# A change to a kernel

A Trainium2 kernel in Tile for eight cores. Each change is traced through the code before it is run; then its result is given, and at the end why.

## The inputs

From the reference program:

~~~python
kernel_name = 'mk_flamingo_gated_d1_seqx_r4_d8b72b'
~~~

The reference program's inputs, by name, type and shape, before any split over the cores:

~~~text
x: bfloat16 [8, 512, 256]
ctx_1024: bfloat16 [8, 1024, 256]
g_xattn: bfloat16 [1]
g_ffn: bfloat16 [1]
L0_xattn_cos: bfloat16 [1024, 32]
L0_xattn_sin: bfloat16 [1024, 32]
L0_xattn_ln_lat_g: bfloat16 [256]
L0_xattn_ln_lat_b: bfloat16 [256]
L0_xattn_ln_ctx_g: bfloat16 [256]
L0_xattn_ln_ctx_b: bfloat16 [256]
L0_xattn_Wq: bfloat16 [256, 1024]
L0_xattn_Wkv: bfloat16 [256, 2048]
L0_xattn_Wo: bfloat16 [1024, 256]
L0_xattn_bo: bfloat16 [256]
L0_ffn_router_w: bfloat16 [64, 256]
L0_ffn_correction_bias: bfloat16 [64]
L0_ffn_up_w: bfloat16 [64, 256, 128]
L0_ffn_down_w: bfloat16 [64, 128, 256]
L0_ffn_shared_up_w: bfloat16 [256, 512]
L0_ffn_shared_down_w: bfloat16 [512, 256]
~~~

## The kernel

This version passes the check below.

~~~python
from contextlib import ExitStack
import concourse.bass as bass
import concourse.tile as tile
from concourse import mybir
from concourse.masks import make_identity
F32 = mybir.dt.float32
BF = mybir.dt.bfloat16
ACT = mybir.ActivationFunctionType
ALU = mybir.AluOpType
AX = mybir.AxisListType
PSUM = bass.MemoryType.PSUM
DRAM = bass.MemoryType.DRAM
CLIP = 11.0
E_LO = 2.789468092868925e-10
R_MAX_BITS = 0x49742400
EPS = 1e-5
def input_shard_spec():
    b = ("core_a", "core_b", "hbm")
    return {"x": (b, None, None), "ctx_1024": (b, None, None)}
def run(tc, ins, outs, safe, fxp):
    nc = tc.nc
    V, S, G, T, SY = nc.vector, nc.scalar, nc.gpsimd, nc.tensor, nc.sync
    out = outs[0]
    def after(ins_, dep):
        tc.add_manual_dep(ins_.ins, dep.ins.name,
                          mybir.DependencyInfo(mybir.DependencyClass.Sync, mybir.DependencyReason.DATA),
                          reason="pace the load")
    es = ExitStack()
    con = es.enter_context(tc.tile_pool(name="con", bufs=1))
    pp = es.enter_context(tc.tile_pool(name="pp", bufs=2, space=PSUM))
    dr = es.enter_context(tc.tile_pool(name="dr", bufs=1, space=DRAM))
    eb = ExitStack()
    pb = eb.enter_context(tc.tile_pool(name="pb", bufs=1, side="right"))
    wb = eb.enter_context(tc.tile_pool(name="wb", bufs=2, side="right"))
    ea = ExitStack()
    pa = ea.enter_context(tc.tile_pool(name="pa", bufs=1))
    wa = ea.enter_context(tc.tile_pool(name="wa", bufs=2))
    idf = con.tile([128, 128], F32, name="idf")
    idb = con.tile([128, 128], BF, name="idb")
    make_identity(nc, idf[:])
    G.tensor_copy(idb[:], idf[:])
    mhalf = con.tile([128, 4], F32, name="mhalf")
    V.memset(mhalf[:], -0.5)
    warm = con.tile([128, 2], F32, name="warm")
    S.activation(warm[:], mhalf[:, 0:2], ACT.Exp)
    kT = pb.tile([128, 8, 1024], BF, name="kT")
    zw = kT[:, 0, 0:512]
    V.memset(zw, 0.0)
    sgn = con.tile([128, 1], F32, name="sgn")
    for r in range(4):
        V.memset(sgn[r * 32:(r + 1) * 32, :], -1.0 if r % 2 == 0 else 1.0)
    ctx = pa.tile([128, 8, 256], BF, name="ctx")
    x = pa.tile([128, 4, 256], BF, name="x")
    wkv = pa.tile([128, 2, 2048], BF, name="wkv")
    wq = pb.tile([128, 2, 1024], BF, name="wq")
    wo = con.tile([128, 8, 256], BF, name="wo")
    cs = pa.tile([128, 2, 8, 32], BF, name="cs")
    lnp = pa.tile([128, 4, 2], BF, name="lnp")
    gts = con.tile([128, 2], BF, name="gts")
    bo = pa.tile([128, 256], BF, name="bo")
    rw = con.tile([64, 256], BF, name="rw")
    cbias = con.tile([128, 64], BF, name="cbias")
    upw = con.tile([128, 64, 2, 128], BF, name="upw")
    dnw = con.tile([128, 64, 256], BF, name="dnw")
    suw = con.tile([128, 2, 512], BF, name="suw")
    sdw = con.tile([128, 4, 256], BF, name="sdw")
    cin = ins["ctx_1024"][0, :, :].rearrange("(p i) d -> p i d", i=8)
    for c in range(4):
        SY.dma_start(out=ctx[:, 2 * c:2 * c + 2, :], in_=cin[:, 2 * c:2 * c + 2, :])
    S.dma_start(out=cs[:, 0], in_=ins["L0_xattn_cos"][:, :].rearrange("(p i) d -> p i d", i=8))
    S.dma_start(out=cs[:, 1], in_=ins["L0_xattn_sin"][:, :].rearrange("(p i) d -> p i d", i=8))
    S.dma_start(out=x[:], in_=ins["x"][0, :, :].rearrange("(p i) d -> p i d", i=4))
    for j, nm in enumerate(("ln_ctx_g", "ln_ctx_b", "ln_lat_g", "ln_lat_b")):
        G.dma_start(out=lnp[:, j, :], in_=ins["L0_xattn_" + nm][:].rearrange("(p h) -> p h", h=2))
    wkvv = ins["L0_xattn_Wkv"][:, :].rearrange("(p h) c -> p h c", h=2)
    wqv = ins["L0_xattn_Wq"][:, :].rearrange("(p h) c -> p h c", h=2)
    SY.dma_start(out=wkv[:, :, 0:512], in_=wkvv[:, :, 0:512])
    SY.dma_start(out=wq[:, :, 0:512], in_=wqv[:, :, 0:512])
    SY.dma_start(out=wkv[:, :, 1024:1536], in_=wkvv[:, :, 1024:1536])
    SY.dma_start(out=wkv[:, :, 512:1024], in_=wkvv[:, :, 512:1024])
    SY.dma_start(out=wkv[:, :, 1536:2048], in_=wkvv[:, :, 1536:2048])
    SY.dma_start(out=wq[:, :, 512:1024], in_=wqv[:, :, 512:1024])
    SY.dma_start(out=gts[:, 0:1], in_=ins["g_xattn"][None, :].to_broadcast([128, 1]))
    SY.dma_start(out=gts[:, 1:2], in_=ins["g_ffn"][None, :].to_broadcast([128, 1]))
    SY.dma_start(out=bo[:], in_=ins["L0_xattn_bo"][None, :].to_broadcast([128, 256]))
    def late_loads():
        SY.dma_start(out=cbias[:], in_=ins["L0_ffn_correction_bias"][None, :].to_broadcast([128, 64]))
        SY.dma_start(out=rw[:], in_=ins["L0_ffn_router_w"][:, :])
        SY.dma_start(out=wo[:], in_=ins["L0_xattn_Wo"][:, :].rearrange("(k p) c -> p k c", p=128))
        SY.dma_start(out=suw[:], in_=ins["L0_ffn_shared_up_w"][:, :].rearrange("(p h) c -> p h c", h=2))
        SY.dma_start(out=sdw[:], in_=ins["L0_ffn_shared_down_w"][:, :].rearrange("(k p) c -> p k c", p=128))
    def load_experts(c, dep):
        e0 = c * 8
        a = G.dma_start(out=upw[:, e0:e0 + 8],
                        in_=ins["L0_ffn_up_w"][e0:e0 + 8].rearrange("e (p h) c -> p e h c", h=2))
        b = G.dma_start(out=dnw[:, e0:e0 + 8], in_=ins["L0_ffn_down_w"][e0:e0 + 8].rearrange("e p c -> p e c"))
        after(a, dep)
        after(b, dep)
    from concourse.mybir import EngineType as ET
    es.enter_context(tc.manual_schedule(engines={ET.PE, ET.Activation, ET.DVE}))
    def ln_stats(pool, src, tiles, nm):
        n = len(tiles)
        st = pool.tile([128, n, 6], F32, name=nm + "st")
        mv = pool.tile([128, n, 2], F32, name=nm + "mv")
        for k, i in enumerate(tiles):
            V.bn_stats(st[:, k, :], src[:, i, :])
        for k in range(n):
            V.bn_aggr(mv[:, k, :], st[:, k, :])
        return mv
    ln32 = pa.tile([128, 4, 2], F32, name="ln32")
    chat = pa.tile([128, 8, 256], BF, name="chat")
    ctxT = pa.tile([128, 2, 1024], BF, name="ctxT")
    latT = pb.tile([128, 2, 512], BF, name="latT")
    cs4 = pa.tile([128, 2, 8, 4, 32], BF, name="cs4")
    for c in range(2):
        S.copy(cs4[:, c], cs[:, c].unsqueeze(2).to_broadcast([128, 8, 4, 32]))
    csT = pa.tile([128, 2, 1024], BF, name="csT")
    def cs_half(c, half):
        pt = pp.tile([128, 512], BF, name="pt", tag="gen")
        for i in range(4):
            T.transpose(pt[:, i * 128:(i + 1) * 128], cs4[:, c, half * 4 + i].rearrange("p r d -> p (r d)"), idb[:])
        dst = csT[:, c, half * 512:(half + 1) * 512]
        if c == 0:
            S.copy(dst, pt[:])
        else:
            V.tensor_scalar(dst, pt[:], sgn[:, 0:1], None, ALU.mult)
    lst = {}
    def stats(q):
        mv = ln_stats(pa, ctx, (2 * q, 2 * q + 1), f"c{q}")
        ve = pa.tile([128, 2], F32, name=f"cve{q}")
        V.tensor_scalar(ve[:], mv[:, :, 1], EPS, None, ALU.add)
        rs = pa.tile([128, 2], F32, name=f"crs{q}")
        G.tensor_tensor(rs[:], ve[:], mhalf[:, 0:2], ALU.pow)
        lst[q] = (mv, rs)
    def hat(q):
        mv, rs = lst[q]
        for k in range(2):
            i = 2 * q + k
            V.tensor_scalar(chat[:, i, :], ctx[:, i, :], mv[:, k, 0:1], rs[:, k:k + 1], ALU.subtract, ALU.mult)
    def ctx_tr(q):
        pt = pp.tile([128, 2, 256], BF, name="pt", tag="gen")
        for h in range(2):
            for k in range(2):
                T.transpose(pt[:, h, k * 128:(k + 1) * 128], chat[:, 2 * q + k, h::2], idb[:])
        for h in range(2):
            S.activation(ctxT[:, h, q * 256:(q + 1) * 256], pt[:, h, :], ACT.Identity,
                         bias=ln32[:, 1, h:h + 1], scale=ln32[:, 0, h:h + 1])
    xst = {}
    def x_stats():
        mv = ln_stats(pa, x, range(4), "x")
        ve = pa.tile([128, 4], F32, name="xve")
        V.tensor_scalar(ve[:], mv[:, :, 1], 1.0 + EPS, EPS * EPS, ALU.mult, ALU.add)
        rs = pa.tile([128, 4], F32, name="xrs")
        G.tensor_tensor(rs[:], ve[:], mhalf[:], ALU.pow)
        xst[0] = (mv, rs)
    xhat = pa.tile([128, 4, 256], BF, name="xhat")
    def x_hat():
        mv, rs = xst[0]
        for i in range(4):
            V.tensor_scalar(xhat[:, i, :], x[:, i, :], mv[:, i, 0:1], rs[:, i:i + 1], ALU.subtract, ALU.mult)
    def lat_half(h):
        pt = pp.tile([128, 512], BF, name="pt", tag="gen")
        for i in range(4):
            T.transpose(pt[:, i * 128:(i + 1) * 128], xhat[:, i, h::2], idb[:])
        if h == 0:
            S.activation(latT[:, h, :], pt[:], ACT.Identity, bias=ln32[:, 3, h:h + 1], scale=ln32[:, 2, h:h + 1])
        else:
            V.tensor_scalar(latT[:, h, :], pt[:], ln32[:, 2, h:h + 1], ln32[:, 3, h:h + 1], ALU.mult, ALU.add)
    th = con.tile([128, 2], F32, name="th")
    vv = pb.tile([128, 8, 16, 65], BF, name="vv")
    G.memset(vv[:, :, :, 64:65], 1.0)
    qT = pb.tile([128, 8, 512], BF, name="qT")
    attnT = [con.tile([128, 8, 256], BF, name=f"attnT{i}") for i in range(2)]
    po_, rot = {}, [0]
    def ptile(nm):
        rot[0] += 1
        if not po_ and rot[0] % 3 == 0:
            return pp.tile([128, 512], F32, name=nm, tag="y", bufs=1)
        return pp.tile([128, 512], F32, name=nm, tag="gen")
    def vpiece(c, st):
        pv = ptile("pv")
        for h in range(2):
            T.matmul(pv[:], ctxT[:, h, st * 128:(st + 1) * 128], wkv[:, h, 1024 + c * 512:1024 + (c + 1) * 512],
                     start=(h == 0), stop=(h == 1))
        dst = vv[:, st, c * 8:(c + 1) * 8, 0:64]
        s_ = pv[:].rearrange("p (a b) -> p a b", b=64)
        if st % 2 == 0:
            S.copy(dst, s_)
        else:
            V.tensor_copy(dst, s_)
    krs = {}
    def kpiece(p, c):
        if c == 0:
            krs[p] = wa.tile([128, 1024], BF, name="kr")
        kr = krs[p]
        pk = ptile("pk")
        for h in range(2):
            T.matmul(pk[:], wkv[:, h, p * 128:(p + 1) * 128], ctxT[:, h, c * 512:(c + 1) * 512],
                     start=(h == 0), stop=(h == 1))
        S.copy(kr[:, c * 512:(c + 1) * 512], pk[:])
        if c == 1:
            ks = wa.tile([128, 1024], BF, name="ks")
            krs[p] = (kr, ks)
            for b in range(4):
                o = b ^ 1
                (SY if b % 2 == 0 else G).dma_start(out=ks[b * 32:(b + 1) * 32, :], in_=kr[o * 32:(o + 1) * 32, :])
    def qpiece(p, hf):
        pq = ptile("pq") if hf == 0 else pp.tile([128, 512], F32, name="pq", tag="gen")
        n0 = hf * 256
        for h in range(2):
            T.matmul(pq[:, 0:256], wq[:, h, p * 128:(p + 1) * 128], latT[:, h, n0:n0 + 256], start=(h == 0), stop=(h == 1))
        V.tensor_copy(qT[:, p, n0:n0 + 256], pq[:, 0:256])
    def rope1(p):
        t1 = wa.tile([128, 1024], BF, name="t1")
        dep = V.tensor_tensor(t1[:], krs[p][0][:], csT[:, 0, :], ALU.mult)
        if p >= 2:
            load_experts(p - 2, dep)
        krs[p] = (t1, krs[p][1])
    def rope2(p):
        t1, ks = krs[p]
        t2 = wa.tile([128, 1024], BF, name="t2")
        V.tensor_tensor(t2[:], ks[:], csT[:, 1, :], ALU.mult)
        krs[p] = (t1, t2)
    def rope3(p):
        t1, t2 = krs.pop(p)
        V.tensor_tensor(kT[:, p, :], t1[:], t2[:], ALU.add)
    rcs = con.tile([128, 2, 8, 2, 2, 1], F32, name="rcs")
    pe_, pc_, av_, at_ = {}, {}, {}, {}
    def dec(g):
        return g // 32, (g // 4) % 8, g % 4
    def qk(g):
        hf, p, u = dec(g)
        sc = pp.tile([128, 2, 2, 256], F32, name="sc", tag="sc")
        for s2 in range(2):
            st = 2 * u + s2
            for hh in range(2):
                a = hh * 64
                T.matmul(sc[:, hh, s2, :], kT[a:a + 64, p, st * 128:(st + 1) * 128],
                         qT[a:a + 64, p, hf * 256:hf * 256 + 256], start=True, stop=True)
        pe = wb.tile([128, 2, 2, 256], BF, name="pe", bufs=3)
        S.activation(pe[:], sc[:], ACT.Exp, bias=-CLIP, scale=0.125)
        pe_[g] = pe
    def clip(g):
        pc = wb.tile([128, 2, 2, 256], BF, name="pc", bufs=4)
        V.tensor_scalar(pc[:], pe_.pop(g)[:], 1.0, E_LO, ALU.min, ALU.max)
        pc_[g] = pc
    def avm(g):
        hf, p, u = dec(g)
        if u == 0:
            av_[0] = pp.tile([128, 2, 2, 65], F32, name="av", tag="av", bufs=1)
        av, pc = av_[0], pc_.pop(g)
        for s2 in range(2):
            for hh in range(2):
                for nt in range(2):
                    T.matmul(av[:, hh, nt, :], pc[:, hh, s2, nt * 128:(nt + 1) * 128],
                             vv[:, 2 * u + s2, 2 * p + hh, :], start=(u + s2 + hh + nt == 0),
                             stop=(u == 3 and s2 == 1), skip_group_check=True)
        if u == 3:
            rc = rcs[:, hf, p]
            V.reciprocal(rc, av[:, :, :, 64:65])
            attn = wb.tile([128, 2, 2, 64], BF, name="attn")
            V.tensor_tensor(attn[:].rearrange("p n h d -> p h n d"), av[:, :, :, 0:64],
                            rc.to_broadcast([128, 2, 2, 64]), ALU.mult)
            at_[g] = attn
    def fin(g):
        hf, p, u = dec(g)
        attn = at_.pop(g)
        pt = pp.tile([128, 256], BF, name="pta", tag="gen")
        for nt in range(2):
            T.transpose(pt[:, nt * 128:(nt + 1) * 128], attn[:, nt].rearrange("p h d -> p (h d)"), idb[:])
        V.tensor_copy(attnT[hf][:, p, :], pt[:])
    def wo_acc(hf, p):
        if p == 0:
            po_[hf] = pp.tile([128, 2, 256], F32, name="po", tag="y", bufs=1)
        for nt in range(2):
            T.matmul(po_[hf][:, nt, :], attnT[hf][:, p, nt * 128:(nt + 1) * 128], wo[:, p, :],
                     start=(p + nt == 0), stop=(p == 7), skip_group_check=True)
    def exact(hf):
        for p in range(8):
            attn = wb.tile([128, 2, 2, 64], BF, name="attn")
            for hh in range(2):
                a = hh * 64
                for nt in range(2):
                    n0 = hf * 256 + nt * 128
                    sc = pp.tile([128, 2, 512], F32, name="sc", tag="sc")
                    for c in range(2):
                        T.matmul(sc[:, c, :], qT[a:a + 64, p, n0:n0 + 128], kT[a:a + 64, p, c * 512:(c + 1) * 512],
                                 start=True, stop=True)
                    sc1 = sc[:].rearrange("p a b -> p (a b)")
                    cl = wb.tile([128, 1024], F32, name="cl", bufs=1)
                    V.tensor_scalar(cl[:], sc1, 8.0 * CLIP, -8.0 * CLIP, ALU.min, ALU.max)
                    nm = wb.tile([128, 1], F32, name="nm")
                    V.tensor_reduce(nm[:], cl[:], AX.X, ALU.max)
                    V.tensor_scalar(nm[:], nm[:], -0.125, None, ALU.mult)
                    pe = wb.tile([128, 1024], BF, name="pe")
                    S.activation(pe[:], cl[:], ACT.Exp, bias=nm[:, 0:1], scale=0.125)
                    pt = pp.tile([128, 1024], BF, name="pt", tag="gen")
                    for st in range(8):
                        T.transpose(pt[:, st * 128:(st + 1) * 128], pe[:, st * 128:(st + 1) * 128], idb[:])
                    pc = wb.tile([128, 1024], BF, name="pc")
                    V.tensor_copy(pc[:], pt[:])
                    av = pp.tile([128, 65], F32, name="av", tag="av", bufs=1)
                    for st in range(8):
                        T.matmul(av[:], pc[:, st * 128:(st + 1) * 128], vv[:, st, 2 * p + hh, :],
                                 start=(st == 0), stop=(st == 7))
                    rr = wb.tile([128, 1], F32, name="rr")
                    V.reciprocal(rr[:], av[:, 64:65])
                    V.tensor_scalar(attn[:, nt, hh, :], av[:, 0:64], rr[:, 0:1], None, ALU.mult)
            at_[hf * 32 + p * 4] = attn
            fin(hf * 32 + p * 4)
            wo_acc(hf, p)
    def spin(n):
        pz = pp.tile([128, 512], F32, name="pz", tag="av", bufs=1)
        for _ in range(n):
            T.matmul(pz[:], zw[:, 0:128], zw, start=True, stop=True)
    spin(9)
    S.copy(ln32[:, 0:2], lnp[:, 0:2])
    stats(0)
    stats(1)
    hat(0)
    ctx_tr(0)
    cs_half(0, 0)
    spin(1)
    stats(2)
    hat(1)
    ctx_tr(1)
    cs_half(0, 1)
    kpiece(0, 0)
    stats(3)
    hat(2)
    spin(1)
    ctx_tr(2)
    hat(3)
    ctx_tr(3)
    spin(2)
    kpiece(0, 1)
    x_stats()
    S.copy(ln32[:, 2:4], lnp[:, 2:4])
    x_hat()
    cs_half(1, 0)
    cs_half(1, 1)
    rope1(0)
    lat_half(0)
    lat_half(1)
    qpiece(0, 0)
    kpiece(1, 0)
    kpiece(1, 1)
    rope2(0)
    rope3(0)
    vpiece(0, 0)
    vpiece(0, 1)
    late_loads()
    S.activation(th[:], gts[:], ACT.Tanh)
    xb = con.tile([128, 4, 256], F32, name="xb")
    def make_xb():
        tbo = pa.tile([128, 256], F32, name="tbo", tag="tbo")
        V.tensor_scalar(tbo[:], bo[:], th[:, 0:1], None, ALU.mult)
        dep = V.tensor_tensor(xb[:], x[:], tbo[:].unsqueeze(1).to_broadcast([128, 4, 256]), ALU.add)
        load_experts(6, dep)
        load_experts(7, dep)
    fills = {}
    def put(slot, *fs):
        fills.setdefault(slot, []).extend(fs)
    lates = {}
    def late(slot, *fs):
        lates.setdefault(slot, []).extend(fs)
    put(0, lambda: vpiece(0, 2))
    late(0, lambda: rope1(1))
    late(1, lambda: rope2(1))
    late(2, lambda: rope3(1))
    put(1, lambda: vpiece(0, 3), lambda: kpiece(2, 0))
    put(2, lambda: vpiece(0, 4), lambda: kpiece(2, 1), lambda: qpiece(1, 0))
    late(3, lambda: rope1(2))
    late(5, lambda: rope2(2))
    late(6, lambda: rope3(2))
    put(3, lambda: vpiece(0, 5))
    put(4, lambda: vpiece(0, 6))
    put(5, lambda: vpiece(0, 7), lambda: qpiece(2, 0))
    for p in range(3, 8):
        put(4 * p - 9, lambda p=p: kpiece(p, 0))
        put(4 * p - 8, lambda p=p: kpiece(p, 1))
        put(4 * p - 6, lambda p=p: qpiece(p, 0))
        late(6 if p == 3 else 4 * p - 7, lambda p=p: rope1(p))
        late(4 * p - 5, lambda p=p: rope2(p))
        late(4 * p - 4, lambda p=p: rope3(p))
    for i, s0 in enumerate((6, 9, 10, 13, 14, 17, 18, 21)):
        put(s0, lambda i=i: vpiece(1, i))
    for p in range(8):
        put(27 + 4 * p, lambda p=p: qpiece(p, 1))
    late(27, make_xb)
    rT = con.tile([128, 2, 64], F32, name="rT")
    rwf = pa.tile([64, 256], F32, name="rwf", tag="tbo")
    def make_rT():
        pt = pp.tile([128, 2, 64], F32, name="ptr", tag="gen")
        for h in range(2):
            T.transpose(pt[:, h, :], rwf[:, h::2], idf[0:64, 0:64])
        V.tensor_copy(rT[:], pt[:])
    late(24, lambda: V.tensor_copy(rwf[:], rw[:]))
    put(26, make_rT)
    x1 = con.tile([128, 4, 256], F32, name="x1")
    xTb = [con.tile([128, 2, 256], BF, name=f"xTb{i}") for i in range(2)]
    cBs = {}
    def trans(hf, pool, pf):
        mv1 = pf.tile([128, 2, 2], F32, name=f"mv1{hf}")
        st1 = pf.tile([128, 2, 6], F32, name=f"st1{hf}")
        vt = pf.tile([128, 2], F32, name=f"vt{hf}")
        frs = pf.tile([128, 2], F32, name=f"frs{hf}")
        def x1_(nt):
            V.scalar_tensor_tensor(x1[:, 2 * hf + nt, :], po_[hf][:, nt, :], th[:, 0:1], xb[:, 2 * hf + nt, :],
                                   ALU.mult, ALU.add)
        def bn_(nt):
            V.bn_stats(st1[:, nt, :], x1[:, 2 * hf + nt, :])
        x1_(0)
        x1_(1)
        yield
        bn_(0)
        bn_(1)
        V.bn_aggr(mv1[:, 0, :], st1[:, 0, :])
        V.bn_aggr(mv1[:, 1, :], st1[:, 1, :])
        V.tensor_scalar(vt[:], mv1[:, :, 1], EPS, None, ALU.add)
        G.tensor_tensor(frs[:], vt[:], mhalf[:, 0:2], ALU.pow)
        yield
        xn = pf.tile([128, 2, 256], F32, name="xn", tag="xn")
        for i in range(2):
            V.tensor_scalar(xn[:, i, :], x1[:, 2 * hf + i, :], mv1[:, i, 0:1], frs[:, i:i + 1],
                            ALU.subtract, ALU.mult)
        yield
        yield
        xTf = pf.tile([128, 2, 256], F32, name="xTf", tag="xTf")
        pt = pp.tile([128, 2, 256], F32, name="ptf", tag="gen")
        for h in range(2):
            for i in range(2):
                T.transpose(pt[:, h, i * 128:(i + 1) * 128], xn[:, i, h::2], idf[:])
        yield
        S.copy(xTf[:], pt[:])
        V.tensor_copy(xTb[hf][:], pt[:])
        yield
        yield
        plg = pp.tile([128, 2, 64], F32, name="plg", tag="gen")
        for i in range(2):
            for h in range(2):
                T.matmul(plg[:, i, :], xTf[:, h, i * 128:(i + 1) * 128], rT[:, h, :], start=(h == 0), stop=(h == 1))
        tl = lambda n, *sh, dt=F32: pf.tile([128, *sh], dt, name=n, tag="r_" + n)
        sco = tl("sco", 2, 64)
        S.activation(sco[:], plg[:], ACT.Exp, scale=-1.0)
        yield
        sfc = tl("sfc", 2, 64)
        V.tensor_scalar(sco[:], sco[:], 1.0, None, ALU.add)
        V.reciprocal(sco[:, 0, :], sco[:, 0, :])
        yield
        V.reciprocal(sco[:, 1, :], sco[:, 1, :])
        V.tensor_tensor(sfc[:], sco[:], cbias[:].unsqueeze(1).to_broadcast([128, 2, 64]), ALU.add)
        yield
        a = sfc[:].rearrange("p i (g e) -> p (i g) e", e=8)
        t8 = tl("t8", 16, 8)
        for k in range(16):
            V.max(t8[:, k, :], a[:, k, :])
            if k % 8 == 7:
                yield
        gs = tl("gs", 2, 8)
        V.tensor_tensor(gs[:].rearrange("p i g -> p (i g)"), t8[:, :, 0], t8[:, :, 1], ALU.add)
        g8 = tl("g8", 2, 8)
        for i in range(2):
            V.max(g8[:, i, :], gs[:, i, :])
        gm = tl("gm", 2, 8)
        V.tensor_tensor(gm[:], gs[:], g8[:, :, 3:4].to_broadcast([128, 2, 8]), ALU.is_ge)
        yield
        msk = tl("msk", 2, 64)
        V.tensor_tensor(msk[:].rearrange("p i (g e) -> p (i g) e", e=8), a,
                        gm[:].rearrange("p i g -> p (i g)").unsqueeze(2).to_broadcast([128, 16, 8]), ALU.mult)
        m8, rp = tl("m8", 2, 8), tl("rep", 2, 64)
        for i in range(2):
            V.max(m8[:, i, :], msk[:, i, :])
        yield
        for i in range(2):
            V.match_replace(rp[:, i, :], m8[:, i, :], msk[:, i, :], -1e30)
        w = tl("w", 2, 64)
        V.tensor_tensor(w[:], rp[:], msk[:], ALU.is_lt)
        yield
        V.tensor_tensor(w[:], w[:], sco[:], ALU.mult)
        ws = tl("ws", 2)
        V.tensor_reduce(ws[:], w[:], AX.X, ALU.add)
        yield
        V.tensor_scalar(ws[:], ws[:], 1e-20, 0.4, ALU.add, ALU.mult)
        wr = tl("wr", 2, 1)
        V.reciprocal(wr[:, :, 0], ws[:])
        cmb = tl("cmb", 2, 64, dt=BF)
        V.tensor_tensor(cmb[:], w[:], wr[:].to_broadcast([128, 2, 64]), ALU.mult)
        yield
        if hf == 1:
            yield
        pc = pp.tile([64, 256], BF, name="pcT", tag="gen")
        for i in range(2):
            T.transpose(pc[:, i * 128:(i + 1) * 128], cmb[:, i, :], idb[:])
        yield
        cT = con.tile([64, 256], BF, name="cT")
        V.tensor_copy(cT[:], pc[:])
        cd = dr.tile([64, 256], BF, name=f"cd{hf}")
        SY.dma_start(out=cd[:], in_=cT[:])
        cB = pool.tile([128, 64, 256], BF, name=f"cB{hf}")
        cBs[hf] = cB
        for c in range(8):
            SY.dma_start(out=cB[:, c * 8:(c + 1) * 8, :],
                         in_=cd[c * 8:(c + 1) * 8, :].unsqueeze(0).to_broadcast([128, 8, 256]))
    NE = 68
    pools = {}
    class Ffn:
        def __init__(self, t0, nt, steps, ytag, lag):
            self.t0, self.nt, self.blocks, self.lag = t0, nt, steps, lag
            self.y, self.ytag = None, ytag
            self.j = 0
            self.hs, self.qs = {}, {}
        def up(self, j):
            bl, tag, pool = self.blocks[j]
            work = pools[pool]
            n, hf, N = len(bl), self.t0 // 2, self.nt * 128
            n0 = (self.t0 % 2) * 128
            sc = pp.tile([128, n, N], F32, name="u", tag=tag)
            for k, b in enumerate(bl):
                for h in range(2):
                    wt = suw[:, h, b * 128:(b + 1) * 128] if b < 4 else upw[:, b - 4, h, :]
                    T.matmul(sc[:, k, :], wt, xTb[hf][:, h, n0:n0 + N], start=(h == 0), stop=(h == 1))
            r = work.tile([128, n, N], BF, name="r")
            S.activation(r[:], sc[:], ACT.Relu)
            if bl[-1] < 4:
                hh = work.tile([128, n, N], BF, name="hh")
                V.tensor_tensor(hh[:], r[:], r[:], ALU.mult)
                self.hs[j] = hh
            else:
                q = work.tile([128, n, N], BF, name="q")
                if hf == 0 and pool == "f" and j % 2:
                    S.activation(q[:], r[:], ACT.Square)
                else:
                    V.tensor_tensor(q[:], r[:], r[:], ALU.mult)
                self.qs[j] = q
        def mul(self, j):
            if j not in self.qs:
                return
            bl, tag, pool = self.blocks[j]
            n, hf, N = len(bl), self.t0 // 2, self.nt * 128
            n0 = (self.t0 % 2) * 128
            hh = pools[pool].tile([128, n, N], BF, name="hh")
            V.tensor_tensor(hh[:], self.qs.pop(j)[:], cBs[hf][:, bl[0] - 4:bl[0] - 4 + n, n0:n0 + N], ALU.mult)
            self.hs[j] = hh
        def down(self, j):
            hh = self.hs.pop(j)
            if self.y is None:
                self.y = pp.tile([128, self.nt, 256], F32, name=f"y{self.t0}", tag=self.ytag, bufs=1)
            for k, b in enumerate(self.blocks[j][0]):
                wt = sdw[:, b, :] if b < 4 else dnw[:, b - 4, :]
                for i in range(self.nt):
                    T.matmul(self.y[:, i, :], hh[:, k, i * 128:(i + 1) * 128], wt,
                             start=(b == 0 and i == 0), stop=(b == NE - 1), skip_group_check=True)
        def step(self):
            nj = len(self.blocks)
            j = self.j
            if j >= nj + self.lag:
                return False
            if self.lag > 1 and 1 <= j <= nj:
                self.mul(j - 1)
            if j < nj:
                self.up(j)
            if self.lag == 1 and j < nj:
                self.mul(j)
            if j >= self.lag:
                self.down(j - self.lag)
            self.j += 1
            return True
        def finish(self, flag=False):
            while self.step():
                pass
            t0, nt = self.t0, self.nt
            n = nt * 256
            yo = con.tile([128, n + (2 if flag else 0)], BF, name=f"yo{t0}")
            V.scalar_tensor_tensor(yo[:, 0:n], self.y[:].rearrange("p a b -> p (a b)"), th[:, 1:2],
                                   x1[:, t0:t0 + nt, :].rearrange("p a b -> p (a b)"), ALU.mult, ALU.add)
            if flag:
                V.tensor_reduce(yo[:, n:n + 2], rcs[:].rearrange("p a b c d o -> p a (b c d o)"), AX.X, ALU.max)
            return yo
    def emit(t0, nt, yo):
        n = nt * 256
        w = yo.shape[1]
        ev = pg.tile([128, 8, w], BF, name=f"ev{t0}", tag=f"ev{nt}")
        with tc.collective(replica_groups=[list(range(8))], shared_outs=[ev[:]], sems=1) as cc:
            (recv,) = cc.sems
            inc = cc.remote_dma_broadcast_einops(ev[:], yo[:], remote_sem=recv, repeat="R p f -> S p R f")
            cc.wait_inc(recv, inc, acquire=[ev[:]])
        SY.dma_start(out=out[:, :, :].rearrange("r (p i) d -> p r (i d)", i=4)[:, :, t0 * 256:t0 * 256 + n],
                     in_=ev[:, :, 0:n])
        return ev
    def close():
        eg.close()
        ef.close()
        es.close()
    if safe:
        for s in sorted(set(fills) | set(lates)):
            for f in fills.get(s, []) + lates.get(s, []):
                f()
        ea.close()
        ef = ExitStack()
        pf = ef.enter_context(tc.tile_pool(name="pf", bufs=1, reuse_waits="tile"))
        wf = ef.enter_context(tc.tile_pool(name="wf", bufs=3, reuse_waits="tile"))
        exact(0)
        for _ in trans(0, pf, pf):
            pass
        exact(1)
        eb.close()
        eg = ExitStack()
        pg = eg.enter_context(tc.tile_pool(name="pg", bufs=1, side="right", reuse_waits="tile"))
        wg = eg.enter_context(tc.tile_pool(name="wg", bufs=3, side="right", reuse_waits="tile"))
        pools["g"] = wg
        for _ in trans(1, pg, pf):
            pass
        for t0 in (0, 2):
            f = Ffn(t0, 2, [(list(range(b, b + 4)), "sc", "g") for b in range(0, NE, 4)], "y", 1)
            emit(t0, 2, f.finish())
        close()
        return None
    LAG = 3
    st = {}
    fA = Ffn(0, 2, [([2 * j, 2 * j + 1], "sc", "f") for j in range(34)], "av", 2)
    for g in range(64):
        if g == 34:
            ea.close()
            ef = ExitStack()
            pf = ef.enter_context(tc.tile_pool(name="pf", bufs=1, reuse_waits="tile"))
            wf = ef.enter_context(tc.tile_pool(name="wf", bufs=3, reuse_waits="tile"))
            pools["f"] = wf
            st["t"] = trans(0, pf, pf)
        qk(g)
        for f in fills.get(g, ()):
            f()
        if g >= LAG:
            avm(g - LAG)
        if g == 36:
            wo_acc(0, 7)
        elif g % 4 == (LAG + 2) % 4 and g > 5 and g != 37:
            wo_acc(*dec(g - LAG - 3)[0:2])
        if g >= 1:
            clip(g - 1)
        if g % 4 == LAG % 4 and g > 4:
            fin(g - LAG - 1)
        for f in lates.get(g, ()):
            f()
        if g >= 37 and g % 4 != 3:
            next(st["t"], None)
    clip(63)
    avm(61)
    avm(62)
    fA.step()
    wo_acc(1, 6)
    avm(63)
    fA.up(1)
    fin(63)
    fA.up(2)
    wo_acc(1, 7)
    fA.j = 2
    eb.close()
    eg = ExitStack()
    pg = eg.enter_context(tc.tile_pool(name="pg", bufs=1, side="right", reuse_waits="tile"))
    wg = eg.enter_context(tc.tile_pool(name="wg", bufs=3, side="right", reuse_waits="tile"))
    pools["g"] = wg
    for k, _ in enumerate(trans(1, pg, pf)):
        if k == 0:
            fA.mul(1)
            fA.down(0)
            fA.j = 3
        else:
            fA.step()
    bl = [[0, 1, 2, 3]] + [list(range(b, b + 8)) for b in range(4, 60, 8)] + [[60, 61, 62, 63], [64, 65], [66, 67]]
    f2 = Ffn(2, 1, [(b, "sc", "g") for b in bl[:-3] + [list(range(60, 68))]], "y", 2)
    f3 = Ffn(3, 1, [(b, "sc", "g") for b in bl], "av", 2)
    def handoff(fa, fb):
        while fa.j < len(fa.blocks):
            fa.step()
        for _ in range(2):
            fa.step()
            fb.mul(fb.j - 1)
            fb.up(fb.j)
            fb.j += 1
    handoff(fA, f2)
    evA = emit(0, 2, fA.finish(flag=True))
    handoff(f2, f3)
    emit(2, 1, f2.finish())
    fm = con.tile([128, 1], F32, name="fm")
    V.tensor_reduce(fm[:], evA[:, :, 512:514], AX.XY, ALU.max)
    for _ in range(4):
        f3.step()
    pt = pp.tile([1, 128], F32, name="ptg", tag="gen")
    T.transpose(pt[:], fm[:], idf[:])
    f3.step()
    fx = fxp.tile([1, 1], F32, name="fx")
    V.tensor_reduce(fx[:], pt[:], AX.X, ALU.max)
    emit(3, 1, f3.finish())
    close()
    return fx
def kernel(tc, ins, outs):
    nc = tc.nc
    with tc.tile_pool(name="fxp", bufs=1) as fxp:
        fx = run(tc, ins, outs, False, fxp)
        rv = nc.values_load(fx[:].bitcast(mybir.dt.int32), skip_runtime_bounds_check_because="only compared")
        with tc.If(rv >= R_MAX_BITS):
            run(tc, ins, outs, True, fxp)
~~~

## The check

Each version is built for the chip and then run in the instruction-level simulator with its race detector on. The run must end, and the outputs must be finite and agree with the reference within bounds. A version can fail by a data race, a semaphore race, a deadlock, NaN or inf, wrong values, a read of memory that it has not written, or a refusal by the build. The simulator fills memory that was never written with NaN and refuses most reads of bytes that still belong to an earlier tile. Tile gives a tile its slot at its first write; tiles of one tag take their slots in the order in which the code first writes them, while other ready work may be reordered; a deadlock over slots is found when the kernel is built.

## Change 1, to the kernel above

~~~diff
--- before.py
+++ after.py
@@ -67,9 +67,10 @@
     cin = ins["ctx_1024"][0, :, :].rearrange("(p i) d -> p i d", i=8)
     for c in range(4):
         SY.dma_start(out=ctx[:, 2 * c:2 * c + 2, :], in_=cin[:, 2 * c:2 * c + 2, :])
+    S.dma_start(out=x[:, 0:2], in_=ins["x"][0, :, :].rearrange("(p i) d -> p i d", i=4)[:, 0:2])
     S.dma_start(out=cs[:, 0], in_=ins["L0_xattn_cos"][:, :].rearrange("(p i) d -> p i d", i=8))
     S.dma_start(out=cs[:, 1], in_=ins["L0_xattn_sin"][:, :].rearrange("(p i) d -> p i d", i=8))
-    S.dma_start(out=x[:], in_=ins["x"][0, :, :].rearrange("(p i) d -> p i d", i=4))
+    S.dma_start(out=x[:, 2:4], in_=ins["x"][0, :, :].rearrange("(p i) d -> p i d", i=4)[:, 2:4])
     for j, nm in enumerate(("ln_ctx_g", "ln_ctx_b", "ln_lat_g", "ln_lat_b")):
         G.dma_start(out=lnp[:, j, :], in_=ins["L0_xattn_" + nm][:].rearrange("(p h) -> p h", h=2))
     wkvv = ins["L0_xattn_Wkv"][:, :].rearrange("(p h) c -> p h c", h=2)
@@ -146,26 +147,27 @@
             S.activation(ctxT[:, h, q * 256:(q + 1) * 256], pt[:, h, :], ACT.Identity,
                          bias=ln32[:, 1, h:h + 1], scale=ln32[:, 0, h:h + 1])
     xst = {}
-    def x_stats():
-        mv = ln_stats(pa, x, range(4), "x")
-        ve = pa.tile([128, 4], F32, name="xve")
+    def x_stats(hf):
+        mv = ln_stats(pa, x, (2 * hf, 2 * hf + 1), f"x{hf}")
+        ve = pa.tile([128, 2], F32, name=f"xve{hf}")
         V.tensor_scalar(ve[:], mv[:, :, 1], 1.0 + EPS, EPS * EPS, ALU.mult, ALU.add)
-        rs = pa.tile([128, 4], F32, name="xrs")
-        G.tensor_tensor(rs[:], ve[:], mhalf[:], ALU.pow)
-        xst[0] = (mv, rs)
+        rs = pa.tile([128, 2], F32, name=f"xrs{hf}")
+        G.tensor_tensor(rs[:], ve[:], mhalf[:, 0:2], ALU.pow)
+        xst[hf] = (mv, rs)
     xhat = pa.tile([128, 4, 256], BF, name="xhat")
-    def x_hat():
-        mv, rs = xst[0]
-        for i in range(4):
-            V.tensor_scalar(xhat[:, i, :], x[:, i, :], mv[:, i, 0:1], rs[:, i:i + 1], ALU.subtract, ALU.mult)
-    def lat_half(h):
-        pt = pp.tile([128, 512], BF, name="pt", tag="gen")
-        for i in range(4):
-            T.transpose(pt[:, i * 128:(i + 1) * 128], xhat[:, i, h::2], idb[:])
-        if h == 0:
-            S.activation(latT[:, h, :], pt[:], ACT.Identity, bias=ln32[:, 3, h:h + 1], scale=ln32[:, 2, h:h + 1])
-        else:
-            V.tensor_scalar(latT[:, h, :], pt[:], ln32[:, 2, h:h + 1], ln32[:, 3, h:h + 1], ALU.mult, ALU.add)
+    def x_hat(hf):
+        mv, rs = xst[hf]
+        for k in range(2):
+            i = 2 * hf + k
+            V.tensor_scalar(xhat[:, i, :], x[:, i, :], mv[:, k, 0:1], rs[:, k:k + 1], ALU.subtract, ALU.mult)
+    def x_tr(hf):
+        pt = pp.tile([128, 2, 256], BF, name="pt", tag="gen")
+        for h in range(2):
+            for k in range(2):
+                T.transpose(pt[:, h, k * 128:(k + 1) * 128], xhat[:, 2 * hf + k, h::2], idb[:])
+        n0 = hf * 256
+        S.activation(latT[:, 0, n0:n0 + 256], pt[:, 0], ACT.Identity, bias=ln32[:, 3, 0:1], scale=ln32[:, 2, 0:1])
+        V.tensor_scalar(latT[:, 1, n0:n0 + 256], pt[:, 1], ln32[:, 2, 1:2], ln32[:, 3, 1:2], ALU.mult, ALU.add)
     th = con.tile([128, 2], F32, name="th")
     vv = pb.tile([128, 8, 16, 65], BF, name="vv")
     G.memset(vv[:, :, :, 64:65], 1.0)
@@ -192,18 +194,30 @@
     def kpiece(p, c):
         if c == 0:
             krs[p] = wa.tile([128, 1024], BF, name="kr")
-        kr = krs[p]
+        kr = krs[p] if c == 0 or p > 0 else krs[p][0]
         pk = ptile("pk")
         for h in range(2):
             T.matmul(pk[:], wkv[:, h, p * 128:(p + 1) * 128], ctxT[:, h, c * 512:(c + 1) * 512],
                      start=(h == 0), stop=(h == 1))
         S.copy(kr[:, c * 512:(c + 1) * 512], pk[:])
-        if c == 1:
-            ks = wa.tile([128, 1024], BF, name="ks")
-            krs[p] = (kr, ks)
-            for b in range(4):
-                o = b ^ 1
-                (SY if b % 2 == 0 else G).dma_start(out=ks[b * 32:(b + 1) * 32, :], in_=kr[o * 32:(o + 1) * 32, :])
+        if c == 0 and p > 0:
+            return
+        c0 = c * 512 if p == 0 else 0
+        if p > 0 or c == 0:
+            krs[p] = (kr, wa.tile([128, 1024], BF, name="ks"))
+        ks = krs[p][1]
+        for b in range(4):
+            o = b ^ 1
+            (SY if b % 2 == 0 else G).dma_start(out=ks[b * 32:(b + 1) * 32, c0:(c + 1) * 512],
+                                                in_=kr[o * 32:(o + 1) * 32, c0:(c + 1) * 512])
+    def rope_half(c):
+        kr, ks = krs[0]
+        s_ = slice(c * 512, (c + 1) * 512)
+        t1 = wa.tile([128, 1024], BF, name="t1")
+        V.tensor_tensor(t1[:, 0:512], kr[:, s_], csT[:, 0, s_], ALU.mult)
+        t2 = wa.tile([128, 1024], BF, name="t2")
+        V.tensor_tensor(t2[:, 0:512], ks[:, s_], csT[:, 1, s_], ALU.mult)
+        V.tensor_tensor(kT[:, 0, s_], t1[:, 0:512], t2[:, 0:512], ALU.add)
     def qpiece(p, hf):
         pq = ptile("pq") if hf == 0 else pp.tile([128, 512], F32, name="pq", tag="gen")
         n0 = hf * 256
@@ -319,36 +333,27 @@
     stats(1)
     hat(0)
     ctx_tr(0)
+    x_stats(0)
+    hat(1)
     cs_half(0, 0)
-    spin(1)
+    ctx_tr(1)
+    x_hat(0)
+    kpiece(0, 0)
+    cs_half(1, 0)
+    S.copy(ln32[:, 2:4], lnp[:, 2:4])
+    x_tr(0)
+    qpiece(0, 0)
     stats(2)
-    hat(1)
-    ctx_tr(1)
-    cs_half(0, 1)
-    kpiece(0, 0)
     stats(3)
+    spin(2)
     hat(2)
-    spin(1)
     ctx_tr(2)
     hat(3)
     ctx_tr(3)
-    spin(2)
     kpiece(0, 1)
-    x_stats()
-    S.copy(ln32[:, 2:4], lnp[:, 2:4])
-    x_hat()
-    cs_half(1, 0)
-    cs_half(1, 1)
-    rope1(0)
-    lat_half(0)
-    lat_half(1)
-    qpiece(0, 0)
+    rope_half(0)
     kpiece(1, 0)
     kpiece(1, 1)
-    rope2(0)
-    rope3(0)
-    vpiece(0, 0)
-    vpiece(0, 1)
     late_loads()
     S.activation(th[:], gts[:], ACT.Tanh)
     xb = con.tile([128, 4, 256], F32, name="xb")
@@ -364,25 +369,29 @@
     lates = {}
     def late(slot, *fs):
         lates.setdefault(slot, []).extend(fs)
-    put(0, lambda: vpiece(0, 2))
-    late(0, lambda: rope1(1))
-    late(1, lambda: rope2(1))
-    late(2, lambda: rope3(1))
-    put(1, lambda: vpiece(0, 3), lambda: kpiece(2, 0))
-    put(2, lambda: vpiece(0, 4), lambda: kpiece(2, 1), lambda: qpiece(1, 0))
+    put(0, lambda: cs_half(0, 1), lambda: cs_half(1, 1), lambda: vpiece(0, 0))
+    late(0, lambda: rope_half(1))
+    put(1, lambda: vpiece(0, 1), lambda: kpiece(2, 0))
+    late(1, lambda: rope1(1))
+    put(2, lambda: qpiece(1, 0), lambda: vpiece(0, 2), lambda: kpiece(2, 1))
+    late(2, lambda: rope2(1), lambda: rope3(1))
+    put(3, lambda: vpiece(0, 3), lambda: vpiece(0, 4))
     late(3, lambda: rope1(2))
+    put(4, lambda: vpiece(0, 5))
+    put(5, lambda: vpiece(0, 6), lambda: vpiece(0, 7))
     late(5, lambda: rope2(2))
     late(6, lambda: rope3(2))
-    put(3, lambda: vpiece(0, 5))
-    put(4, lambda: vpiece(0, 6))
-    put(5, lambda: vpiece(0, 7), lambda: qpiece(2, 0))
+    put(6, lambda: qpiece(2, 0))
+    late(22, lambda: x_stats(1))
+    late(23, lambda: x_hat(1))
+    put(24, lambda: x_tr(1))
     for p in range(3, 8):
-        put(4 * p - 9, lambda p=p: kpiece(p, 0))
-        put(4 * p - 8, lambda p=p: kpiece(p, 1))
+        put(7 if p == 3 else 4 * p - 9, lambda p=p: kpiece(p, 0))
+        put(8 if p == 3 else 4 * p - 8, lambda p=p: kpiece(p, 1))
         put(4 * p - 6, lambda p=p: qpiece(p, 0))
-        late(6 if p == 3 else 4 * p - 7, lambda p=p: rope1(p))
-        late(4 * p - 5, lambda p=p: rope2(p))
-        late(4 * p - 4, lambda p=p: rope3(p))
+        late(9 if p == 3 else 4 * p - 7, lambda p=p: rope1(p))
+        late(12 if p == 3 else 4 * p - 5, lambda p=p: rope2(p))
+        late(13 if p == 3 else 4 * p - 4, lambda p=p: rope3(p))
     for i, s0 in enumerate((6, 9, 10, 13, 14, 17, 18, 21)):
         put(s0, lambda i=i: vpiece(1, i))
     for p in range(8):
~~~

### Trace

1. Hunks in order.
- Loads: `x` arrives as two S-queue DMAs, slices `0:2` and `2:4`.
- `x_stats`, `x_hat` and `x_tr` take a half. They touch tiles `x0st`/`x1st`, `xve*`, `xrs*` [128,2], `xhat`, one `gen` PSUM tile and `latT` columns `hf*256`.
- `kpiece`: for p=0 the `ks` swap is done per half. `rope_half` is new, with tags `t1`/`t2` in `wa` (bufs 2).
- Prologue: reordered. `vpiece(0,0)`, `vpiece(0,1)`, `cs_half(*,1)` and the second x half move into slots.
- Slot tables: slots 0 to 6 are rewritten. For p=3, K pieces go to 7 and 8, `rope1` to 9, `rope2` to 12 and `rope3` to 13.

2. x halves. `x_stats(0)` reads `x[:, 0:2]`, written by the first S DMA. `mv` is [128,2,2], so `mv[:, k, 0:1]` and `rs[:, k:k + 1]` with k in 0,1 are in range. `mhalf[:, 0:2]` matches `ve`. The pow runs on G with SBUF operands only, which is legal since only PSUM is barred to that engine. `ln32[:, 2:4]` is written by `S.copy` before `x_tr(0)`. These reads have their writers.

3. `x_tr`: `pt` is [128,2,256] BF, 1024 bytes, inside one 2 KiB bank. S reads `pt[:, 0]` and V reads `pt[:, 1]`. Could they collide on one bank? The Trainium skill says that two engines in one bank and quadrant raise an error even when both only read. Here both accesses are to one tile, and Tile serializes same-bank pairs of two engines within a tensor; `ctxT` and `latT` outputs are SBUF. Closed.

4. Second x half: who needs `latT[:, :, 256:512]`? Only `qpiece(p, 1)` at `put(27 + 4 * p, ...)`. Its writer is `put(24, lambda: x_tr(1))`, after late 22 and 23. `pa` closes at g=34, later than these. `qpiece(0,0)` reads columns 0:256, written by `x_tr(0)` just above it. In order.

5. `kpiece(0, c)`. For c=0: `kr = krs[0]`, the fresh tile; `c0 = 0`; `krs[0] = (kr, ks)`; DMAs move columns 0:512. For c=1: `kr = krs[0][0]`, `c0 = 512`, same `ks`, columns 512:1024. For p=1, c=0 returns early with `krs[1]` still a tile; c=1 then builds the pair with `c0 = 0` and moves 0:1024. All bytes of `ks` are covered before their readers: `rope_half(0)` follows `kpiece(0,1)`, and `rope_half(1)` runs at late 0. `csT` half 0 comes from `cs_half(0,0)` and `cs_half(1,0)`; half 1 from `put(0, ...)`. Also `kpiece(0,0)` needs `ctxT` 0:512, given by `ctx_tr(0)` and `ctx_tr(1)`.

6. Overwrite of `zw`: it lies in `kT[:, 0, 0:512]`, which `rope_half(0)` writes. The last `spin(2)` is issued earlier, and the tracked WAR holds the V write. Fine.

7. Slots in `wa`. `kr2` at slot 1 needs `kr0`, last read by `rope_half(1)` at late 0. `t1` order: half 0, half 1, p=1 (late 1), p=2 (late 3), p=3 and p=4 (late 9). The tile of p=1 is freed at late 2 and that of p=2 at late 6. At late 13 `rope3(3)` is registered before `rope1(5)`, so a `t1` slot frees first. `ks5` comes at put 12; `ks4` has been freed by `rope2(4)` at late 11 (4*4-5). No cycle appears.

8. V pieces. `avm(0)` at g=3 needs st 0,1 (put 0 and 1). `avm(1)` at g=4 needs st 2,3 (put 2 and 3). `avm(2)` at g=5 needs 4,5 (put 3 and 4). `avm(3)` at g=6 needs 6,7 (put 5). All precede.

9. K rows against `qk`. The loop calls `qk(g)` first, then fills, `avm`, `clip`, and only last `lates.get(g, ())`.
- g=0,1: p=0, columns 0:512, from `rope_half(0)` in the prologue.
- g=2,3: columns 512:1024, from `rope_half(1)` at late 0.
- g=4: p=1, from `rope3(1)` at late 2; `qpiece(1,0)` at put 2.
- g=8: p=2, from `rope3(2)` at late 6; `qpiece(2,0)` at put 6.
- g=12: `dec(12)` is hf=0, p=(12//4)%8=3, u=0. The writer is `late(13 if p == 3 else 4 * p - 4, lambda p=p: rope3(p))`, at the end of g=13. `qk(12)` and `qk(13)` read `kT[a:a + 64, 3, 0:512]` before it.
- g=16: p=4, `rope3(4)` at late 12. g=28: p=7, `rope3(7)` at late 24. Both early enough.

10. Can anything else have written `kT[:, 3, 0:512]` by then? The memset covers `kT[:, 0, 0:512]` only; `rope_half` writes plane 0; `rope3(1)` and `rope3(2)` write planes 1 and 2; `rope3(4)` at late 12 writes plane 4. Nothing writes plane 3 earlier. The old code had `rope3(3)` at late 8.

11. Could the scheduler move `rope3(3)` ahead of `qk(12)`? PE, Activation and DVE are under `manual_schedule`, so their streams follow code order. Dependencies come from the traced history: the matmul of `qk(12)` is traced first, so the later V write has a WAR edge on it, not the reverse. The write is therefore ordered after the read. That also rules out an unordered race, and rules out a deadlock, since the matmul waits for nothing to come.

12. What the bytes hold: `kT` has its slot from the memset, so the tile itself is live, but plane 3 is untouched in the first, non-safe `run`. It is the first tile of `pb`, with no earlier tile on those bytes, so the simulator's NaN fill stands there. The score matmuls of g=12 take it as the stationary operand, spoiling `sc` columns for 512 keys of heads 6 and 7. Whether `clip`'s min/max would hide the NaN comes after the read and does not undo it.

13. The safe run drains all slots before `exact(0)`, so plane 3 is complete there; the fault is in the main path, which always executes.

14. Weighing: the halves, swaps, slots and V pieces hold together. The late `rope3(3)` is certain on every schedule: `qk(12)` and `qk(13)` read K rows of pair 3 that have not been written. The forecast is failure by a read of never-written memory, with NaN scores as its consequence.

Verdict before the run: it reads memory that it has not written, or goes out of bounds (chance of passing: 3 in 100).

### Result

The version read memory that it had not written, or went out of bounds.

~~~text
concourse.bass_interp.WorkerFailure: Worker process crashed during simulation: 1 (exit code 1), 2 (exit code 1), 3 (exit code 1), 4 (exit code 1), 5 (exit code 1), 6 (exit code 1), 7 (exit code 1), 8 (exit code 1)
Worker 1 raised RuntimeError: Attempt to read data for sbuf tensor kT_128 (id: 10) accessed memory that's uninitialized
(The other workers' errors are in this exception's `raised`, and on stderr.)
~~~

## Trying a fix

Steps 9 to 11 already found this. The message's `kT_128` is likely their `kT`, its suffix and id 10 unexplained; worker 1 is one of eight. `qk(12)` and `qk(13)` need plane 3, so `rope2(3)` and then `rope3(3)` must run by slot 11, after `rope1(3)` at 9.

~~~diff
--- before.py
+++ after.py
@@ -391,6 +391,6 @@
         put(4 * p - 6, lambda p=p: qpiece(p, 0))
         late(9 if p == 3 else 4 * p - 7, lambda p=p: rope1(p))
-        late(12 if p == 3 else 4 * p - 5, lambda p=p: rope2(p))
-        late(13 if p == 3 else 4 * p - 4, lambda p=p: rope3(p))
+        late(10 if p == 3 else 4 * p - 5, lambda p=p: rope2(p))
+        late(11 if p == 3 else 4 * p - 4, lambda p=p: rope3(p))
     for i, s0 in enumerate((6, 9, 10, 13, 14, 17, 18, 21)):
         put(s0, lambda i=i: vpiece(1, i))
~~~

Plane 3 is written at the end of g=11, before `qk(12)`. Both `ks` halves exist from slot 8. The `t2` tile of pair 3 takes the slot freed by `rope3(1)` at 2, and that of pair 4 the one freed at 6; `ks5` at 12 finds `ks3` released. No space is added. The other pairs' K, Q and V writes precede their readers. The remaining risk is a hidden fault in the reordered prologue, which seems small. Chance of passing: 90 in 100.

The patched version passed the check.

The run confirms that moving pair 3's `rope2` and `rope3` to slots 10 and 11 suffices in the simulator, where no second fault shows; the patched version was not run on a chip. It cures the fault and gives up only two slots of postponement; the change otherwise stands. Restoring `late(4 * p - 4, ...)` alone would not do while `rope1(3)` stays at 9.

## Why change 1 failed

The deciding rule comes from the code: the `rope3(p)` that fills a K plane must run in a slot before the first `qk(g)` that reads the plane, because lates come last in the loop body. For pair p that first read is at g=4p. Before the change, `late(4 * p - 4, ...)` put the writes of pairs 3 to 7 four slots ahead of it, and those of pairs 1 and 2, at late 2 and late 6, came two slots ahead.

A chip would be harmed too (not run): TensorE would take leftover SBUF bytes as K for heads 6 and 7, giving wrong scores with nothing to refuse them.

The trace in hindsight. The forecast of failure before the first run was right. Step 9 decided it by setting `qk(12)` against `late(13 if p == 3 ...)`; step 10 excluded every other writer of plane 3.

Step 12 is false in "spoiling `sc` columns for 512 keys", said of g=12. With u=0, g=12 covers st 0 and 1, which is 256 keys; 512 is the sum of g=12 and g=13. Within each `sc[:, hh, s2, :]` the keys lie on the partitions, since `kT` is the stationary operand, and the columns are queries.

Step 11 takes `manual_schedule` to mean code order, which no printed line defines; the order of tracing alone carries its conclusion. The first result settles that the read itself stops the run, so the doubt about `clip` hiding NaN never arises. The patched version's pass bears out step 14's view that the halves, swaps, slots and V pieces hold together in the simulator.

To carry over. When a software-pipelined schedule is retimed through slot tables, compare for each range of bytes that is read the slot of its last needed producer with the slot of its first consumer, counting where in the loop body fills, reads and late work run. A plane may be filled in parts: columns 512:1024 of plane 0 are written at late 0, after `qk(0)` has read columns 0:256, and still before `qk(2)` needs them. Give special-cased trips such as `if p == 3` their own check.
